# A change to a kernel

A Trainium2 kernel in raw Bass. Each change is traced through the code before it is run; then its result is given, and at the end why.

## The inputs

The reference program's inputs, by name, type and shape:

~~~text
x: float32 [8, 256, 256]
ctx_1024: float32 [8, 77, 256]
L0_attn_mem: float32 [64, 256]
L0_attn_wq: float32 [256, 256]
L0_attn_wk: float32 [256, 256]
L0_attn_wv: float32 [256, 256]
L0_attn_wo: float32 [256, 256]
L0_attn_w1: float32 [1024, 256]
L0_attn_b1: float32 [1024]
L0_attn_w2: float32 [256, 1024]
L0_attn_b2: float32 [256]
L0_attn_lin1: float32 [256, 256]
L0_attn_lin2: float32 [256, 256]
L0_attn_alpha: float32 []
L0_attn_theta: float32 []
L0_xattn_Wq: float32 [256, 256]
L0_xattn_bq: float32 [256]
L0_xattn_Wk: float32 [256, 256]
L0_xattn_bk: float32 [256]
L0_xattn_Wv: float32 [256, 256]
L0_xattn_bv: float32 [256]
L0_xattn_Wo: float32 [256, 256]
L0_xattn_bo: float32 [256]
L0_ffn_router_w: float32 [256, 8]
L0_ffn_router_b: float32 [8]
L0_ffn_routed_w1: float32 [8, 256, 128]
L0_ffn_routed_w3: float32 [8, 256, 128]
L0_ffn_routed_w2: float32 [8, 128, 256]
L0_ffn_shared_w1: float32 [2, 256, 128]
L0_ffn_shared_w3: float32 [2, 256, 128]
L0_ffn_shared_w2: float32 [2, 128, 256]
L1_attn_q_proj: float32 [16, 256, 16]
L1_attn_k_proj: float32 [16, 256, 16]
L1_attn_v_proj: float32 [16, 256, 16]
L1_attn_q_bias: float32 [16, 1, 16]
L1_attn_k_bias: float32 [16, 1, 16]
L1_attn_v_bias: float32 [16, 1, 16]
L1_attn_ln1_g: float32 [256]
L1_attn_ln1_b: float32 [256]
L1_attn_ln2_g: float32 [256]
L1_attn_ln2_b: float32 [256]
L1_attn_ff1_w: float32 [256, 512]
L1_attn_ff1_b: float32 [512]
L1_attn_ff2_w: float32 [512, 256]
L1_attn_ff2_b: float32 [256]
L1_xattn_Wq1: float32 [16, 256, 16]
L1_xattn_bq1: float32 [16, 16]
L1_xattn_Wk1: float32 [16, 256, 16]
L1_xattn_bk1: float32 [16, 16]
L1_xattn_Wv1: float32 [16, 256, 16]
L1_xattn_bv1: float32 [16, 16]
L1_xattn_Wo1: float32 [256, 256]
L1_xattn_bo1: float32 [256]
L1_xattn_Wq2: float32 [16, 256, 16]
L1_xattn_bq2: float32 [16, 16]
L1_xattn_Wk2: float32 [16, 256, 16]
L1_xattn_bk2: float32 [16, 16]
L1_xattn_Wv2: float32 [16, 256, 16]
L1_xattn_bv2: float32 [16, 16]
L1_xattn_Wo2: float32 [256, 256]
L1_xattn_bo2: float32 [256]
L1_ffn_kernel: bfloat16 [256, 256]
L1_ffn_input_scale: float32 [1]
L1_ffn_kernel_scale: float32 [1]
L1_ffn_bias: bfloat16 [256]
L2_attn_w_qkv: float32 [192, 256]
L2_attn_w_out: float32 [256, 64]
L2_xattn_Wq: float32 [256, 256]
L2_xattn_bq: float32 [256]
L2_xattn_Wk: float32 [256, 256]
L2_xattn_bk: float32 [256]
L2_xattn_Wv: float32 [256, 256]
L2_xattn_bv: float32 [256]
L2_xattn_Wo: float32 [256, 256]
L2_xattn_bo: float32 [256]
L2_ffn_gamma_x: float32 [256]
L2_ffn_gamma_slot: float32 [256]
L2_ffn_slot_embeds: float32 [8, 128, 256]
L2_ffn_w1: float32 [256, 1024]
L2_ffn_w2: float32 [1024, 256]
L3_attn_Wa: float32 [256, 256]
L3_attn_ba: float32 [256]
L3_attn_Wb: float32 [256, 256]
L3_attn_bb: float32 [256]
L3_attn_Wc: float32 [256, 256]
L3_attn_bc: float32 [256]
L3_attn_gamma: float32 [256]
L3_attn_beta: float32 [256]
L3_attn_h0: float32 [1, 256]
L3_xattn_fm_w: float32 [16, 16]
L3_xattn_fm_b: float32 [16]
L3_xattn_fc_w: float32 [256, 512]
L3_xattn_fc_b: float32 [256]
L3_ffn_cn_w1: float32 [256, 256]
L3_ffn_cn_b1: float32 [256]
L3_ffn_cn_w2: float32 [256, 128]
L3_ffn_cn_b2: float32 [128]
L3_ffn_cn_w3: float32 [128, 64]
L3_ffn_cn_b3: float32 [64]
L3_ffn_cn_w4: float32 [64, 1]
L3_ffn_cn_b4: float32 [1]
L3_ffn_gc_w1: float32 [256, 128]
L3_ffn_gc_b1: float32 [128]
L3_ffn_gc_w2: float32 [128, 64]
L3_ffn_gc_b2: float32 [64]
L3_ffn_gc_w3: float32 [64, 1]
L3_ffn_gc_b3: float32 [1]
L3_ffn_adaptive_range: float32 [1]
~~~

## The kernel

This version passes the check below. Parts that the changes do not touch are left out, as marked.

~~~python
from contextlib import ExitStack
import concourse.bass as bass
from concourse import mybir
F32 = mybir.dt.float32
BF16 = mybir.dt.bfloat16
U32 = mybir.dt.uint32
I32 = mybir.dt.int32
ALU = mybir.AluOpType
ACT = mybir.ActivationFunctionType
AX = mybir.AxisListType.X
P = 128
B, SEQ, D = 8, 256, 256
# ... lines 13 to 29 left out
PACKS = {
# ... lines 31 to 34 left out
    "L1_attn": [("wq", KC * H * PAD), ("wk", KC * H * PAD), ("wv", KC * H * VW), ("ff1", KC * FF),
# ... lines 36 to 47 left out
ROWS = {
# ... lines 49 to 51 left out
    "L1_attn": [("bv", H * VW), ("ff2b", D)],
# ... lines 53 to 59 left out
SPREAD = {"L1_attn": ["ln1_g", "ln1_b", "ln2_g", "ln2_b"]}
# ... lines 61 to 73 left out
    at, out = 0, {}
# ... lines 75 to 80 left out
class SignalPool:
    def __init__(self, nc, ctx):
        self.nc, self.ctx, self.sems, self.raised, self.own = nc, ctx, {}, {}, {}
    def called(self, stage, name):
        if name in COMMON:
            return name
        own = self.own.setdefault(stage, {})
# ... lines 88 to 94 left out
class Signals:
    def __init__(self, pool, stage, trips, lanes, ahead=(), **per):
        self.stage, self.trips, self.lanes, self.per = stage, trips, lanes, per
        at = {n: pool.called(stage, n) for n in per}
        self.sems = {n: pool.lanes(at[n], lanes) for n in per}
        self.before = [(sem, value) for n in ("done", "zT") if n in pool.sems
                       for sem, value in zip(pool.sems[n], pool.raised[n]) if value]
        self.base = {n: list(pool.raised[at[n]]) for n in per}
        for n, k in per.items():
            for lane in range(lanes):
                pool.raised[at[n]][lane] += trips * k + (n in ahead)
        self.ends = [pool.raised["done"][lane] for lane in (0, 1)]
    def up(self, name, lane=0):
        return self.sems[name][lane], 1
    def at(self, name, lane, trip, n):
        k = self.per[name]
        assert n <= k, (self.stage, name, n, k)
        return self.sems[name][lane], trip * k + (self.base[name][lane] + n)
class Chain:
    def __init__(self, eng, sig, lane, trip):
        self.eng, self.sig, self.lane, self.trip, self.n = eng, sig, lane, trip, 0
# ... lines 116 to 119 left out
    def close(self):
        assert self.n == self.sig.per["dve_step"], (self.sig.stage, self.n)
# ... lines 122 to 126 left out
        self.tensor, self.size, self.at = tensor, size, 0
# ... lines 128 to 142 left out
def enter(k, eng, sig):
    for sem, value in sig.before:
        eng.wait_ge(sem, value)
    sem, value = k.loaded[sig.stage]
# ... lines 147 to 150 left out
def x_of(k, trip, lane, lanes=2):
# ... lines 152 to 156 left out
def w_of(k, stage, name, rows=None):
    at, n = k.pack[stage][name]
    ap = k.slot[stage][:, at:at + n]
    return ap if rows is None else ap.rearrange("p (r n) -> p r n", r=rows)
def row_of(k, stage, name):
    at, n = k.rows[stage][name]
    return k.rowslot[stage][0:1, at:at + n]
def spread_of(k, stage, name):
    at, n = k.spread[stage][name]
    return k.slot[stage][:, at:at + n]
def col_of(k, name, c=0, parts=P):
    at, _ = k.colpos[name]
# ... lines 169 to 173 left out
    at, n = k.maskpos[name]
# ... lines 175 to 179 left out
    link(dve.tensor_scalar(y.bitcast(I32), v.bitcast(I32), -0.5, RSQRT_GUESS, ALU.mult, ALU.add))
    for _ in range(3):
        link(dve.scalar_tensor_tensor(t, y, -0.5, y, ALU.mult, ALU.mult))
        link(dve.tensor_tensor(t, t, v, ALU.mult))
        link(dve.scalar_tensor_tensor(y, t, 1.5, y, ALU.add, ALU.mult))
def layernorm(k, ch, src, dst, st):
    v = k.nc.vector
    for t in (0, 1):
        ins = v.bn_stats(st[:, 6 * t:6 * t + 6], src[:, t, :])
    ch.link(ins)
    hold(k, ch.eng, "vector")
    for t in (0, 1):
        ins = v.bn_aggr(st[:, 12 + 2 * t:14 + 2 * t], st[:, 6 * t:6 * t + 6])
    ch.link(ins)
    ch.link(v.tensor_scalar(st[:, 16:18], st[:, 13:16:2], LN_EPS, None, ALU.add))
    rsqrt(k, ch.link, st[:, 18:20], st[:, 16:18], st[:, 20:22])
    for t in (0, 1):
        ins = v.tensor_scalar(dst[:, t, :], src[:, t, :], st[:, 12 + 2 * t:13 + 2 * t], st[:, 18 + t:19 + t],
# ... lines 198 to 204 stand in the diff
    dve.wait_ge(*sig.at("done", lane, trip, 0))
    hold(k, dve, "vector")
    for t in (0, 1):
        k.nc.vector.bn_stats(k.stats[:, bass.ds((tile + t) * 6, 6)], k.xs[:, bass.ds(tile + t, 1), :].squeeze(1))
def norms_vector(k, dve, s):
    v = k.nc.vector
    ch = Chain(dve, s.sig, 0, 0)
    hold(k, dve, "vector")
    of = lambda t: k.stats[:, 6 * (SPARE + t):6 * (SPARE + t + 1)]
    for t in range(TILES - s.fresh, TILES):
        ins = v.bn_stats(of(t), k.xs[:, SPARE + t, :])
    ch.link(ins)
    hold(k, dve, "vector")
    for t in range(TILES):
        ins = v.bn_aggr(k.norm[:, t, :], of(t))
    ch.link(ins)
    ch.link(v.tensor_scalar(k.var, k.norm[:, 0:TILES, 1:2].rearrange("p t o -> p (t o)"), LN_EPS, None, ALU.add))
    rsqrt(k, ch.link, k.rstd[:, 0:TILES], k.var, k.newton)
# ... lines 223 to 227 left out
        ins = k.nc.vector.tensor_scalar(dst[:, t, :], x[:, t, :], norm[:, t, 0:1], rstd[:, t:t + 1], ALU.subtract,
                                        ALU.mult)
# ... lines 230 to 237 left out
    for lane, buf in enumerate(bufs):
        next_z_vector(k, sig, lane, 0, buf)
def later_z_vector(k, dve, sig, bufs, trip):
    for lane, buf in enumerate(bufs):
# ... lines 242 to 253 left out
        ins = k.nc.tensor.matmul(out, lhsT, rhs, start=start and i == 0, stop=i == n - 1)
    if row is not None:
        ins = k.nc.tensor.matmul(out, k.ones[0:1, 0:out.shape[0]], row, start=False, stop=True)
# ... lines 257 to 263 left out
def attention(kind, p="", width=HD, scale=0.25, topk=False):
    return Bag(p=p, rounds=SELF if kind == "self" else CROSS, causal=kind == "self", width=width,
               ones=width < PAD, vw=width + (width < PAD), nk=P if kind == "self" else CTX, scale=scale, topk=topk)
def attention_signals(a):
    n = len(a.rounds)
    per = {"s_ps": 2 * n, "s_sb": 2 * n, "prob": 2 * n}
    if a.topk:
# ... lines 271 to 273 left out
def attention_buffers(c, a, buf):
    nkb = 2 if a.causal else 1
    buf.qT = c.take(HC, SEQ)
    buf.kT = c.take(HC, 4 * (SEQ if a.causal else CTX))
    buf.v = c.take(nkb, H * a.vw)
    buf.s = c.take(4, 512)
    buf.probT = c.take(4, 512)
    buf.raw = c.take(HC, P)
    buf.o = c.take(2, H * a.width)
    if a.width == HD:
        buf.oT = buf.raw.rearrange("p c q -> p (c q)").rearrange("p (c q) -> p c q", c=H * HD // P)
    else:
        buf.oT = c.take(H * a.width // P, SEQ)
    buf.m, buf.rec, buf.sums = c.take(H), c.take(H), c.take(H)
    if a.topk:
        buf.left = c.take(4, 512)
        buf.top = c.take(H, 4 * 8)
# ... lines 291 to 293 left out
def scores_tensor(k, pe, sig, lane, trip, a, buf, r, banks_):
# ... lines 295 to 301 left out
    for b in banks_:
# ... lines 303 to 307 left out
        keys = cut(buf.kT[:, c, :], head=4)[:, h0:h0 + n, 0:nkb * a.nk]
# ... lines 309 to 312 left out
        ins = k.nc.tensor.matmul(out, buf.qT[:, c, t * P:(t + 1) * P], keys, start=not a.causal, stop=True,
# ... lines 314 to 320 left out
def max_vector(k, dve, sig, lane, trip, ch, a, buf, r, half, lo):
    v = k.nc.vector
    s_ps, s_sb, at = half_views(k, lane, a, buf, r, lo)
    dve.wait_ge(*sig.at("left" if a.topk else a.p + "s_ps", lane, trip, 2 * r + half + 1))
    if not a.topk:
# ... lines 326 to 343 left out
    s_ps, s_sb, at = half_views(k, lane, a, buf, r, lo)
# ... lines 345 to 357 left out
    s_ps, s_sb, at = half_views(k, lane, a, buf, r, lo)
# ... lines 359 to 363 left out
        ins = k.nc.scalar.activation(s_sb[:, h, :], s_ps[:, h, :], ACT.Exp, scale=a.scale, bias=m)
# ... lines 365 to 368 left out
    k.nc.scalar.activation(s_sb, s_sb, ACT.Exp, scale=a.scale).then_inc(*sig.up(a.p + "prob", lane))
# ... lines 370 to 374 left out
def probs_tensor(k, pe, sig, lane, trip, a, buf, r):
    t, chunks, nkb = a.rounds[r]
    pe.wait_ge(*(sig.at(a.p + "kept", lane, trip, r + 1) if a.topk else sig.at(a.p + "prob", lane, trip, 2 * r + 2)))
# ... lines 378 to 382 left out
def probsT_scalar(k, act, sig, lane, trip, a, buf, r):
# ... lines 384 to 388 left out
    if a.topk:
# ... lines 390 to 419 left out
    at, n = chunks[0], len(chunks)
# ... lines 421 to 424 left out
    pe.wait_ge(*sig.at(a.p + "raw", lane, trip, r + 1))
    for c in a.rounds[r][1]:
        ins = k.nc.tensor.transpose(bank(k, lane, 1)[:, c * P:(c + 1) * P], buf.raw[:, c, :], k.ident[:, :])
    ins.then_inc(*sig.up(a.p + "back_ps", lane))
def outputs_vector(k, dve, sig, lane, trip, ch, a, buf, r):
    v = k.nc.vector
    t, chunks, nkb = a.rounds[r]
    at, n = 4 * chunks[0], 4 * len(chunks)
    e = a.width
    rec = buf.rec[:, 0:n]
    dve.wait_ge(*sig.at(a.p + "back_ps", lane, trip, r + 1))
    view = bank(k, lane, 1).rearrange("p (h e) -> p h e", h=H)[:, at:at + n, :]
    sums = view[:, :, e:e + 1] if a.ones else buf.sums[:, 0:n].unsqueeze(2)
    ch.link(v.reciprocal(rec.unsqueeze(2), sums))
    v.tensor_tensor(buf.o[:, t, at * e:(at + n) * e].rearrange("p (h e) -> p h e", h=n), view[:, :, 0:e],
                    rec.unsqueeze(2).broadcast_to([P, n, e]), ALU.mult).then_inc(*sig.up(a.p + "o", lane))
def attention_units(a):
    n = len(a.rounds)
# ... lines 443 to 451 stand in the diff
            scores_tensor(k, pe, sig, lane, trip, a, buf, r, (2, 3)).then_inc(*sig.up(a.p + "s_ps", lane))
        if before is not None:
            back_tensor(k, pe, sig, lane, trip, a, buf, before)
        if r is not None:
            scores_tensor(k, pe, sig, lane, trip, a, buf, r, (0,))
        if turned is not None:
# ... lines 458 to 464 stand in the diff
        if a.topk and r is not None:
            left_scalar(k, act, sig, lane, trip, a, bufs[lane], r, *HALVES[0])
            shifted_probs_scalar(k, act, sig, lane, trip, a, bufs[lane], r, *HALVES[0])
        elif r is not None:
            probs_scalar(k, act, sig, lane, trip, a, bufs[lane], r, *HALVES[0])
        if turned is not None:
# ... lines 471 to 486 stand in the diff
            shift_vector(k, dve, sig, lane, trip, a, buf, r, *HALVES[0])
        if turned is not None and not a.topk:
            probsT_vector(k, dve, sig, other, trip, a, bufs[other], turned)
        if r is not None:
            max_vector(k, dve, sig, lane, trip, ch, a, buf, r, *HALVES[1])
            if not a.topk:
                shift_vector(k, dve, sig, lane, trip, a, buf, r, *HALVES[1])
def oT_tensor(k, pe, sig, lane, trip, a, buf):
    pe.wait_ge(*sig.at(a.p + "o", lane, trip, len(a.rounds)))
    for c in range(H * a.width // P):
        for t in (0, 1):
            at = (2 * c + t) * P
            ins = k.nc.tensor.transpose(bank(k, lane, 2 + at // 512)[:, at % 512:at % 512 + P],
                                        buf.o[:, t, c * P:(c + 1) * P], k.ident[:, :])
    ins.then_inc(*sig.up(a.p + "oT_ps", lane))
def oT_scalar(k, act, sig, lane, trip, a, buf):
    n = H * a.width // 256
    act.wait_ge(*sig.at(a.p + "oT_ps", lane, trip, 1))
    k.nc.scalar.activation(buf.oT.rearrange("p c t -> p (c t)"), banks(k, lane, 2, n).rearrange("p b f -> p (b f)"),
                           ACT.Copy).then_inc(*sig.up(a.p + "oT", lane))
def out_tensor(k, pe, sig, lane, trip, a, buf, w, row, kc=KC):
    pe.wait_ge(*sig.at(a.p + "oT", lane, trip, 1))
    for t in (0, 1):
        ins = proj_token(k, bank(k, lane, 0)[:, t * D:(t + 1) * D], buf.oT, t * P, w, row, kc)
    ins.then_inc(*sig.up("out_ps", lane))
def residual_vector(k, dve, sig, lane, trip, i=0):
# ... lines 513 to 517 left out
def zT_tensor(k, pe, sig, trip, bufs, at=1):
    for lane, buf in enumerate(bufs):
        pe.wait_ge(*sig.at("z", lane, trip, 1))
        transpose_z_tensor(k, pe, sig, lane, trip, buf.z, bank(k, lane, at)).then_inc(*sig.up("zT_ps", lane))
def zT_scalar(k, act, sig, trip, bufs, at=1):
    for lane, buf in enumerate(bufs):
# ... lines 524 to 528 left out
    bufs = []
    for _ in range(lanes):
        bufs.append(Bag(z=c.take(2, D), zT=c.take(KC, SEQ), st=c.take(22)))
    return c, bufs
def cross_qkv_tensor(k, pe, sig, lane, trip, a, buf, stage, n=""):
    pe.wait_ge(*sig.at("zT" + n.replace("1", ""), lane, trip, 1))
    pe.wait_ge(*sig.at("ctx", lane, trip, 1))
    if n != "2":
        pe.wait_ge(*sig.at("done", lane, trip, 0))
    wq, wk, wv = (w_of(k, stage, w + n, KC) for w in ("wq", "wk", "wv"))
    for c in range(HC):
        proj_feature(k, bank(k, lane, c // 2)[:, c % 2 * SEQ:(c % 2 + 1) * SEQ], wq, buf.zT, c * P, P)
    for c in range(HC):
        proj_feature(k, bank(k, lane, 2)[:, c * P:c * P + CTX], wk, buf.ctxT, c * P, P)
    products(k, bank(k, lane, 3)[0:CTX, 0:H * VW], [(buf.ctxT[:, c, :], wv[:, c, :]) for c in range(KC)],
             row_of(k, stage, "bv" + n)).then_inc(*sig.up(a.p + "qkv_ps", lane))
def q_scalar(k, act, sig, lane, trip, a, buf, bq):
    act.wait_ge(*sig.at(a.p + "qkv_ps", lane, trip, 1))
    for c in range(HC):
        ins = k.nc.scalar.activation(buf.qT[:, c, :], bank(k, lane, c // 2)[:, c % 2 * SEQ:(c % 2 + 1) * SEQ],
                                     ACT.Identity, bias=col_of(k, bq, c))
    ins.then_inc(*sig.up(a.p + "q", lane))
def cross_kv_vector(k, dve, sig, lane, trip, a, buf, bk):
    v = k.nc.vector
    dve.wait_ge(*sig.at(a.p + "qkv_ps", lane, trip, 1))
    at, _ = k.colpos[bk]
    for i in range(4):
        rows = slice(PAD * i, PAD * (i + 1))
# ... lines 557 to 565 stand in the diff
    k.nc.gpsimd.tensor_copy(buf.ctxT, k.ctxT[:, :, bass.ts(trip * 2 + lane, CTX)]).then_inc(*sig.up("ctx", lane))
def xattn_plan(k, stage, topk):
    a = attention("cross", topk=topk)
    c, bufs = lane_buffers(k)
    for buf in bufs:
        buf.ctxT = c.take(KC, CTX)
        attention_buffers(c, a, buf)
    more = {"kept": 2} if topk else {}
    norms = norms_plan(k, stage)
    sig = Signals(k.signals, stage, B // 2, 2, AHEAD, z=1, zT_ps=1, zT=1, ctx=1, qkv_ps=1, q=1, kv=1, oT_ps=1, oT=1,
                  out_ps=1, done=1, dve_step=k.steps[stage], **attention_signals(a), **more)
    return Bag(norms=norms, a=a, bufs=bufs, sig=sig, stage=stage)
def xattn_tensor(k, pe, s):
# ... lines 579 to 587 stand in the diff
        for lane, buf in enumerate(s.bufs):
            out_tensor(k, pe, s.sig, lane, trip, s.a, buf, w_of(k, s.stage, "wo", KC), row_of(k, s.stage, "bo"))
def xattn_scalar(k, act, s):
# ... lines 591 to 614 stand in the diff
        for ch in chains:
            ch.close()
def xattn_gpsimd(k, pool, s):
    enter(k, pool, s.sig)
    with pool.Fori(0, s.sig.trips) as trip:
        for lane, buf in enumerate(s.bufs):
            context_gpsimd(k, pool, s.sig, lane, trip, buf)
def memory_plan(k):
    c = Carve(k.arena, k.arena_size)
    buf = Bag(zT_all=c.take(KC, B * SEQ + MEM), z_all=c.take((TILES + 1) * D), swa_all=c.take((TILES + 1) * D),
              kT_mem=c.take(KC, MEM), v_mem=c.take(SH * SVW), dw1=c.take(KC, HID), dw2=c.take(HID // P, D),
              db1=c.take(HID // P), db2=c.take(D), keep=c.take(1))
    start = c.at
    def window_buffers():
        s = c.take(4, SEQ)
        return Bag(z=c.take(2, D), zT=c.take(KC, SEQ), qT=c.take(KC, SEQ), kT=c.take(KC, SEQ), v=c.take(2, SH * SVW),
                   s=s, probT=c.take(2, 512), o=s[:, 0, :], oT=s[:, 1, :].rearrange("p (c q) -> p c q", c=KC),
                   m=c.take(8))
    def gradient_buffers():
# ... lines 634 to 641 left out
        c.at = start
# ... lines 643 to 659 left out
    sig = lambda trips, lanes, **per: Signals(k.signals, "L0_attn", trips, lanes, **per)
    norms = norms_plan(k, "L0_attn")
    return Bag(
        buf=buf, norms=norms, first=sig(1, 2, done=1),
# ... lines 664 to 669 left out
class WindowTile:
    def __init__(self, k, shared, buf, t):
        self.t = t
        if t == "mem":
            self.rows, self.mask, self.q = MEM, "swam", slice(0, MEM)
            self.keys = [(shared.kT_mem, slice(0, MEM), MEM, shared.v_mem)]
        elif t == 0:
            self.rows, self.mask, self.q = P, "swa0", slice(0, P)
            self.keys = [(shared.kT_mem, slice(0, MEM), MEM, shared.v_mem), (buf.kT, slice(0, P), P, buf.v[:, 0, :])]
        else:
            self.rows, self.mask, self.q = P, "swa1", slice(P, SEQ)
            self.keys = [(buf.kT, slice(0, P), P, buf.v[:, 0, :]), (buf.kT, slice(P, SEQ), P, buf.v[:, 1, :])]
        self.nk = sum(n for _, _, n, _ in self.keys)
# ... lines 683 to 702 left out
        ins = products(k, bank(k, lane, 3 - 3 * t)[0:min(n, P), 0:SH * SVW],
                       [(zT[:, c, t * P:t * P + min(n, P)], wv[:, c, :]) for c in range(KC)],
                       row_of(k, "L0_attn", "v1"))
    ins.then_inc(*sig.up("qkv_ps", lane))
def window_scores_tensor(k, pe, sig, lane, buf, trip, r, w):
# ... lines 708 to 717 left out
    for c in (0, 1):
        for i in (0, 1):
            at = c * SEQ
            half = slice(SD_ * i, SD_ * (i + 1))
            for kT, cols, nk, _ in w.keys:
                ins = mm(bank(k, lane, 1 + i)[0:w.rows, at:at + nk], buf.qT[half, c, w.q], kT[half, c, cols],
# ... lines 724 to 726 left out
def window_probs_tensor(k, pe, sig, lane, buf, trip, r, w):
    pe.wait_ge(*sig.at("prob", lane, trip, r + 1))
    hold(k, pe, "tensor")
    for c in (0, 1):
        for i in (0, 1):
            at = 0
            for kb, (_, _, nk, _) in enumerate(w.keys):
# ... lines 734 to 738 left out
def window_outputs_tensor(k, pe, sig, lane, buf, trip, r, w):
    pe.wait_ge(*sig.at("probT_a", lane, trip, r + 1))
    for c in (0, 1):
        for i in (0, 1):
            h = 2 * c + i
            for kb, (_, _, nk, v) in enumerate(w.keys):
                s = 2 * c + kb
                ins = k.nc.tensor.matmul(bank(k, lane, 1)[0:w.rows, h * SVW:(h + 1) * SVW],
                                         buf.probT[0:nk, i, s * P:s * P + w.rows], v[0:nk, h * SVW:(h + 1) * SVW],
                                         start=kb == 0, stop=kb == len(w.keys) - 1)
# ... lines 749 to 752 left out
        ins = k.nc.tensor.transpose(bank(k, lane, 2)[:, c * P:c * P + w.rows], buf.o[0:w.rows, c * P:(c + 1) * P],
                                    k.ident[0:w.rows, 0:w.rows])
# ... lines 755 to 762 left out
def window_tensor(k, pe, sig, shared, bufs, trip, mem=False):
# ... lines 764 to 766 left out
        for lane, buf in lanes:
            window_zT_tensor(k, pe, sig, lane, buf, trip)
    for lane, buf in lanes:
# ... lines 770 to 775 left out
def window_scalar(k, act, sig, shared, bufs, trip, mem=False):
# ... lines 777 to 780 left out
        for lane, buf in lanes:
            act.wait_ge(*sig.at("zT_ps", lane, trip, 1))
            a(buf.zT.rearrange("p c t -> p (c t)"), bank(k, lane, 0), ACT.Copy).then_inc(*sig.up("zT", lane))
    for lane, buf in lanes:
# ... lines 785 to 788 left out
    for r in range(len(tiles[0])):
        for lane, buf in lanes:
# ... lines 791 to 793 left out
        for lane, buf in lanes:
            w = tiles[lane][r]
            act.wait_ge(*sig.at("probT_ps", lane, trip, r + 1))
            for kb, (_, _, nk, _) in enumerate(w.keys):
# ... lines 798 to 800 left out
        for lane, buf in lanes:
# ... lines 802 to 805 left out
def window_vector(k, dve, sig, shared, bufs, trip, mem=False):
# ... lines 807 to 809 left out
    chains = [Chain(dve, sig, lane, trip) for lane, _ in lanes]
    n, rows = (MEM, MEM) if mem else (SEQ, P)
    if not mem:
        for lane, buf in lanes:
            ln_vector(k, dve, sig, lane, trip, buf)
    for lane, buf in lanes:
        dve.wait_ge(*sig.at("qkv_ps", lane, trip, 1))
        kT, vv = (shared.kT_mem, shared.v_mem.unsqueeze(1)) if mem else (buf.kT, buf.v)
        v.tensor_copy(kT[:, :, 0:n], bank(k, lane, 2).rearrange("p (c q) -> p c q", c=KC)[:, :, 0:n])
# ... lines 819 to 822 left out
        for lane, buf in lanes:
# ... lines 824 to 830 left out
        for lane, buf in lanes:
# ... lines 832 to 838 left out
        for lane, buf in lanes:
# ... lines 840 to 848 left out
    for lane, buf in lanes:
# ... lines 850 to 855 left out
    for lane, buf in enumerate(bufs):
        pool.wait_ge(*sig.at("zT", lane, trip, 1))
        hold(k, pool, "gpsimd")
        at = trip * 2 + lane
# ... lines 860 to 864 left out
        ins = products(k, bank(k, lane, i)[0:rows, :],
                       [(g.zT[:, c, 0:rows], w_of(k, "L0_attn", "w1T", KC)[:, c, i * 512:(i + 1) * 512])
                        for c in range(KC)], row_of(k, "L0_attn", "b1")[:, i * 512:(i + 1) * 512])
# ... lines 868 to 871 left out
        ins = k.nc.tensor.transpose(bank(k, lane, 2 + c // 4)[:, c % 4 * P:c % 4 * P + rows],
                                    g.a[0:rows, c * P:(c + 1) * P], k.ident[0:rows, 0:rows])
# ... lines 874 to 882 left out
        ins = k.nc.tensor.transpose(bank(k, lane, 1)[:, c * P:c * P + rows], g.e[0:rows, c * P:(c + 1) * P],
                                    k.ident[0:rows, 0:rows])
# ... lines 885 to 888 left out
        ins = products(k, bank(k, lane, 2 + i)[0:rows, :],
                       [(g.eT[:, c, 0:rows], w_of(k, "L0_attn", "w2", KC)[:, c, i * 512:(i + 1) * 512])
                        for c in range(KC)])
# ... lines 892 to 895 left out
        ins = k.nc.tensor.matmul(bank(k, lane, c // 2)[:, c % 2 * D:(c % 2 + 1) * D], g.a[0:rows, c * P:(c + 1) * P],
                                 g.e[0:rows, :])
# ... lines 898 to 914 left out
        for lane, g in enumerate(grads):
# ... lines 916 to 919 left out
    for lane, g in lanes:
# ... lines 921 to 923 left out
    for lane, g in lanes:
# ... lines 925 to 927 left out
    for lane, g in lanes:
# ... lines 929 to 931 left out
def grad_vector(k, dve, sig, shared, grads, trip, rows, mem=False):
    v = k.nc.vector
    lanes = list(enumerate(grads))
    chains = [Chain(dve, sig, lane, trip) for lane, _ in lanes]
# ... lines 936 to 941 left out
    for lane, g in lanes:
# ... lines 943 to 945 left out
    for lane, g in lanes:
# ... lines 947 to 951 left out
    for lane, g in lanes:
# ... lines 953 to 961 left out
    for lane, g in lanes:
# ... lines 963 to 965 left out
    for lane, g in lanes:
# ... lines 967 to 969 left out
    for lane, g in lanes:
# ... lines 971 to 973 left out
    for lane, g in lanes:
# ... lines 975 to 979 left out
def grad_gpsimd(k, pool, sig, shared, grads, trip, rows, mem=False):
    copy = k.nc.gpsimd.tensor_copy
    for lane, g in enumerate(grads):
# ... lines 983 to 996 left out
    at, n = k.colpos["L0_attn_b1"]
# ... lines 998 to 1002 left out
        ins = v.tensor_scalar(grad, grad, theta[0:parts], None, ALU.mult)
# ... lines 1004 to 1006 left out
        ins = v.scalar_tensor_tensor(grad, p, keep[0:parts], grad, ALU.mult, ALU.subtract)
# ... lines 1008 to 1019 left out
        ins = proj_token(k, bank(k, lane, 1)[:, t * D:(t + 1) * D], m.aT, t * P, shared.dw2, shared.db2[0:1, :],
                         HID // P)
# ... lines 1022 to 1030 left out
        ins = proj_token(k, bank(k, lane, 3)[:, t * D:(t + 1) * D], m.omT, t * P, w_of(k, "L0_attn", "lin2", KC))
# ... lines 1032 to 1120 left out
def L0_attn_vector(k, dve, s, x_loaded, const_loaded, n_const):
# ... lines 1122 to 1128 left out
    norms_vector(k, dve, s.norms)
# ... lines 1130 to 1157 left out
def experts_plan(k):
# ... lines 1159 to 1163 left out
    norms = norms_plan(k, "L0_ffn")
    sig = Signals(k.signals, "L0_ffn", B // 2, 2, z=1, zT_ps=1, zT=1, router_ps=1, logit=1, gate=1, h_ps=E_ALL,
                  th=E_ALL, aT=E_ALL, out_ps=E_ROUTED + 1, added=E_ROUTED, done=1, dve_step=k.steps["L0_ffn"])
    return Bag(bufs=bufs, norms=norms, sig=sig)
# ... lines 1168 to 1270 left out
def L0_ffn_vector(k, dve, s):
    enter(k, dve, s.sig)
    norms_vector(k, dve, s.norms)
# ... lines 1274 to 1297 left out
def self_qk_tensor(k, pe, sig, lane, trip, a, buf, stage, left, n=""):
    pe.wait_ge(*sig.at("zT", lane, trip, 1))
    pe.wait_ge(*sig.at(left, lane, trip, 0))
    for i, w in enumerate((w_of(k, stage, "wq" + n, KC), w_of(k, stage, "wk" + n, KC))):
# ... lines 1302 to 1305 left out
def self_v_tensor(k, pe, sig, lane, trip, a, buf, stage, n=""):
    pe.wait_ge(*sig.at(a.p + "q", lane, trip, 1))
    for t in (0, 1):
        ins = proj_token(k, bank(k, lane, t)[:, 0:H * VW], buf.zT, t * P, w_of(k, stage, "wv" + n, KC),
                         row_of(k, stage, "bv" + n))
    ins.then_inc(*sig.up(a.p + "v_ps", lane))
def self_kv_vector(k, dve, sig, lane, trip, a, buf, bk):
# ... lines 1313 to 1315 left out
    for i in range(4):
        rows = slice(PAD * i, PAD * (i + 1))
        src = banks(k, lane, 2, 2)[rows].rearrange("p b f -> p (b f)").rearrange("p (c f) -> p c f", c=HC)
        v.tensor_tensor(buf.kT[rows, :, i * SEQ:(i + 1) * SEQ], src,
# ... lines 1320 to 1322 left out
def block_plan(k):
# ... lines 1324 to 1329 left out
    norms = norms_plan(k, "L1_attn")
    sig = Signals(k.signals, "L1_attn", B // 2, 2, AHEAD, z=1, zT_ps=1, zT=1, qkv_ps=1, q=1, v_ps=1, kv=1, x1=1, x1T_ps=1,
                  x1T=1, f_ps=1, f=1, out_ps=1, taken=1, done=1, dve_step=k.steps["L1_attn"], **attention_signals(a))
    return Bag(norms=norms, a=a, bufs=bufs, sig=sig)
def L1_attn_tensor(k, pe, s):
    sig, st = s.sig, "L1_attn"
    enter(k, pe, sig)
    zT_tensor(k, pe, sig, 0, s.bufs, 2)
    with pe.Fori(0, sig.trips) as trip:
# ... lines 1339 to 1342 left out
        attention_tensor(k, pe, sig, trip, s.a, s.bufs)
# ... lines 1344 to 1359 left out
def L1_attn_scalar(k, act, s):
# ... lines 1361 to 1363 left out
    with act.Fori(0, sig.trips) as trip:
        for lane, buf in enumerate(s.bufs):
            q_scalar(k, act, sig, lane, trip, s.a, buf, "L1_attn_bq")
        attention_scalar(k, act, sig, trip, s.a, s.bufs)
        for lane, buf in enumerate(s.bufs):
            act.wait_ge(*sig.at("x1T_ps", lane, trip, 1))
            k.nc.scalar.activation(buf.x1T.rearrange("p c t -> p (c t)"), bank(k, lane, 2), ACT.Copy)\
                .then_inc(*sig.up("x1T", lane))
        for lane, buf in enumerate(s.bufs):
            act.wait_ge(*sig.at("f_ps", lane, trip, 1))
            for c in range(FF // P):
                ins = k.nc.scalar.activation(buf.f[:, c, :],
                                             bank(k, lane, c // 2)[:, c % 2 * SEQ:(c % 2 + 1) * SEQ], ACT.Relu,
                                             bias=col_of(k, "L1_attn_ff1b", c))
            ins.then_inc(*sig.up("f", lane))
        zT_scalar(k, act, sig, trip + 1, s.bufs, 2)
def gained_ln_vector(k, ch, src, dst, st, gain, shift):
    v = k.nc.vector
    ch.link(layernorm(k, ch, src, dst, st))
    ch.link(v.tensor_tensor(dst, dst, gain.unsqueeze(1).broadcast_to([P, 2, D]), ALU.mult))
    return v.tensor_tensor(dst, dst, shift.unsqueeze(1).broadcast_to([P, 2, D]), ALU.add)
def L1_attn_vector(k, dve, s):
    v, sig = k.nc.vector, s.sig
# ... lines 1387 to 1394 stand in the diff
            stats_vector(k, dve, sig, lane, trip)
        for lane, buf in enumerate(s.bufs):
            self_kv_vector(k, dve, sig, lane, trip, s.a, buf, "L1_attn_bk")
        attention_vector(k, dve, sig, trip, chains, s.a, s.bufs)
        for lane, buf in enumerate(s.bufs):
            ch = chains[lane]
            dve.wait_ge(*sig.at("o", lane, trip, len(s.a.rounds)))
            ch.link(v.tensor_tensor(buf.z, buf.z, buf.o, ALU.add))
            gained_ln_vector(k, ch, buf.z, buf.x1, buf.st, g1, b1).then_inc(*sig.up("x1", lane))
        later_z_vector(k, dve, sig, s.bufs, trip)
        for lane, buf in enumerate(s.bufs):
            ch = chains[lane]
            y = buf.o
            dve.wait_ge(*sig.at("out_ps", lane, trip, 1))
            ch.link(v.tensor_tensor(buf.x1, buf.x1, bank(k, lane, 3).rearrange("p (t d) -> p t d", t=2), ALU.add))
            dve.sem_inc(*sig.up("taken", lane))
            ch.link(gained_ln_vector(k, ch, buf.x1, y, buf.st, g2, b2))
            x = x_of(k, trip, lane)
            v.tensor_tensor(x, x, y, ALU.add).then_inc(*sig.up("done", lane))
            ch.close()
def two_attentions_plan(k):
    a, b = attention("self"), attention("cross", p="c_")
    c, bufs = lane_buffers(k)
    for buf in bufs:
        attention_buffers(c, a, buf)
        buf.second = Bag(zT=buf.zT, ctxT=c.take(KC, CTX), qT=buf.qT, kT=c.take(HC, 4 * CTX), v=buf.v, s=buf.s,
                                     probT=buf.probT, raw=buf.raw, o=buf.o, oT=buf.oT, m=buf.m,
                         rec=buf.rec, sums=buf.sums)
        buf.ctxT = buf.second.ctxT
    norms = norms_plan(k, "L1_xattn")
    sig = Signals(k.signals, "L1_xattn", B // 2, 2, AHEAD, z=1, zT_ps=1, zT=1, ctx=1, qkv_ps=1, q=1, v_ps=1, kv=1, oT_ps=1,
                  oT=1, hT_ps=1, zT2=1, c_qkv_ps=1, c_q=1, c_kv=1, c_oT_ps=1, c_oT=1, out_ps=1, done=1,
                  dve_step=k.steps["L1_xattn"], **attention_signals(a), **attention_signals(b))
    return Bag(norms=norms, a=a, b=b, bufs=bufs, seconds=[buf.second for buf in bufs], sig=sig)
def L1_xattn_tensor(k, pe, s):
# ... lines 1430 to 1432 left out
    with pe.Fori(0, sig.trips) as trip:
# ... lines 1434 to 1437 left out
        attention_tensor(k, pe, sig, trip, s.a, s.bufs)
# ... lines 1439 to 1446 left out
        for lane, buf in enumerate(s.seconds):
            cross_qkv_tensor(k, pe, sig, lane, trip, s.b, buf, st, "2")
        attention_tensor(k, pe, sig, trip, s.b, s.seconds)
        for lane, buf in enumerate(s.seconds):
            oT_tensor(k, pe, sig, lane, trip, s.b, buf)
        zT_tensor(k, pe, sig, trip + 1, s.bufs)
        for lane, buf in enumerate(s.seconds):
            out_tensor(k, pe, sig, lane, trip, s.b, buf, w_of(k, st, "wo2", KC), row_of(k, st, "bo2"))
def L1_xattn_scalar(k, act, s):
# ... lines 1456 to 1458 left out
    with act.Fori(0, sig.trips) as trip:
        for lane, buf in enumerate(s.bufs):
            q_scalar(k, act, sig, lane, trip, s.a, buf, "L1_xattn_bq1")
        attention_scalar(k, act, sig, trip, s.a, s.bufs)
        for lane, buf in enumerate(s.bufs):
            oT_scalar(k, act, sig, lane, trip, s.a, buf)
        for lane, buf in enumerate(s.bufs):
            act.wait_ge(*sig.at("hT_ps", lane, trip, 1))
            for c in range(KC):
                ins = k.nc.scalar.activation(buf.zT[:, c, :], bank(k, lane, 0)[:, c * SEQ:(c + 1) * SEQ],
                                             ACT.Identity, bias=col_of(k, "L1_xattn_bo1", c))
            ins.then_inc(*sig.up("zT2", lane))
        for lane, buf in enumerate(s.seconds):
            q_scalar(k, act, sig, lane, trip, s.b, buf, "L1_xattn_bq2")
        attention_scalar(k, act, sig, trip, s.b, s.seconds)
        for lane, buf in enumerate(s.seconds):
            oT_scalar(k, act, sig, lane, trip, s.b, buf)
        zT_scalar(k, act, sig, trip + 1, s.bufs)
def L1_xattn_vector(k, dve, s):
# ... lines 1478 to 1485 stand in the diff
            stats_vector(k, dve, sig, lane, trip)
        for lane, buf in enumerate(s.bufs):
            self_kv_vector(k, dve, sig, lane, trip, s.a, buf, "L1_xattn_bk1")
        attention_vector(k, dve, sig, trip, chains, s.a, s.bufs)
        for lane, buf in enumerate(s.seconds):
            cross_kv_vector(k, dve, sig, lane, trip, s.b, buf, "L1_xattn_bk2")
        attention_vector(k, dve, sig, trip, chains, s.b, s.seconds)
        later_z_vector(k, dve, sig, s.bufs, trip)
        for lane, buf in enumerate(s.bufs):
            residual_vector(k, dve, sig, lane, trip)
            chains[lane].close()
def round_e4m3(k, link, u, power, near, out):
    v = k.nc.vector
    link(v.tensor_scalar(power.bitcast(U32), u.bitcast(U32), 0x7F800000, None, ALU.bitwise_and))
    link(v.tensor_scalar(power, power, 2.0 ** -6, 1.5 * 2.0 ** 20, ALU.max, ALU.mult))
    link(v.tensor_tensor(near, u, power, ALU.add))
    link(v.tensor_tensor(near, near, power, ALU.subtract))
    link(v.tensor_tensor(power, near, near, ALU.mult))
# ... lines 1504 to 1529 left out
def fp8_plan(k):
# ... lines 1531 to 1537 left out
    norms = norms_plan(k, "L1_ffn")
    prep = Signals(k.signals, "L1_ffn", 1, 1, dve_step=k.steps["fp8_prep"], done=1)
    sig = Signals(k.signals, "L1_ffn", B // 2, 2, z=1, zT_ps=1, zT=1, q=1, out_ps=1, done=1,
                  dve_step=k.steps["L1_ffn"])
    return Bag(norms=norms, bufs=bufs, w=w, prep=prep, sig=sig)
# ... lines 1543 to 1559 left out
def L1_ffn_vector(k, dve, s):
    v, sig, w = k.nc.vector, s.sig, s.w
    enter(k, dve, s.prep)
    norms_vector(k, dve, s.norms)
# ... lines 1564 to 1595 left out
def width_one_plan(k):
# ... lines 1597 to 1606 left out
    norms = norms_plan(k, "L2_attn")
    prep = Signals(k.signals, "L2_attn", 1, 2, done=1)
    sig = Signals(k.signals, "L2_attn", B // 2, 2, z=1, zT_ps=1, zT=1, qkv_ps=1, kv=1, parts=1, s_ps=GROUPS,
                  prob=GROUPS, pv_ps=GROUPS, raw=GROUPS // 2, oT=1, out_ps=1, done=1, dve_step=k.steps["L2_attn"])
    moved = Signals(k.signals, "L2_attn", B // 2, 2, rows=ROWS_DMAS * 16, heads=2 * 4 * 16)
    return Bag(norms=norms, bufs=bufs, prob=prob, prep=prep, sig=sig, moved=moved)
# ... lines 1613 to 1720 left out
def L2_attn_vector(k, dve, s):
    v, sig = k.nc.vector, s.sig
    enter(k, dve, s.prep)
    norms_vector(k, dve, s.norms)
# ... lines 1725 to 1770 left out
def slots_plan(k):
# ... lines 1772 to 1781 left out
    norms = norms_plan(k, "L2_ffn")
    prep = Signals(k.signals, "L2_ffn", 1, 1, se=1, seT_ps=1, seT=1, done=1, dve_step=k.steps["slots_prep"])
    sig = Signals(k.signals, "L2_ffn", B, 1, z=1, zT_ps=1, zT=1, lT_ps=1, ex=1, l=1, l_ps=1, cmax=1, comb=1,
                  disp=1, dispT_ps=1, dispT_a=1, dispT_v=1, slots_ps=1, slots=1, combT_ps=1, combT_a=1, combT_v=1,
                  hid_ps=16, hid=16, proc_ps=2, proc=2, out_ps=1, done=1, dve_step=k.steps["L2_ffn"])
    return Bag(norms=norms, buf=buf, prep=prep, sig=sig)
# ... lines 1788 to 2020 left out
def L2_ffn_vector(k, dve, s):
# ... lines 2022 to 2024 left out
    norms_vector(k, dve, s.norms)
# ... lines 2026 to 2034 left out
def scan_plan(k):
# ... lines 2036 to 2041 left out
    norms = norms_plan(k, "L3_attn")
    prep = Signals(k.signals, "L3_attn", 1, 1, done=1)
    sig = Signals(k.signals, "L3_attn", B // 2, 2, z=1, zT_ps=1, zT=1, abc_ps=1, abc=1, o=1, out_ps=1, done=1,
                  dve_step=k.steps["L3_attn"])
    return Bag(norms=norms, bufs=bufs, ones=ones, prep=prep, sig=sig)
# ... lines 2047 to 2085 left out
def L3_attn_vector(k, dve, s):
    v, sig = k.nc.vector, s.sig
    enter(k, dve, s.prep)
    norms_vector(k, dve, s.norms)
# ... lines 2090 to 2127 left out
def features_plan(k):
# ... lines 2129 to 2133 left out
    norms = norms_plan(k, "L3_xattn")
    sig = Signals(k.signals, "L3_xattn", B // 2, 2, AHEAD, z=1, zT_ps=1, zT=1, ctx=1, qkv_ps=1, q=1, kv=1, oT_ps=1, oT=1,
                  out_ps=1, done=1, dve_step=k.steps["L3_xattn"], **attention_signals(a))
    return Bag(norms=norms, a=a, bufs=bufs, sig=sig)
def L3_xattn_tensor(k, pe, s):
# ... lines 2139 to 2142 left out
    with pe.Fori(0, sig.trips) as trip:
        for lane, buf in enumerate(s.bufs):
            pe.wait_ge(*sig.at("zT", lane, trip, 1))
            pe.wait_ge(*sig.at("ctx", lane, trip, 1))
            pe.wait_ge(*sig.at("done", lane, trip, 0))
            for src, n, at in ((buf.zT, SEQ, 0), (buf.ctxT, CTX, 2)):
                for c in range(HC):
                    out = bank(k, lane, c // 2)[:, c % 2 * SEQ:(c % 2 + 1) * SEQ] if at == 0 else \
                        bank(k, lane, 2)[:, c * P:c * P + CTX]
                    for d in range(KC):
                        k.nc.tensor.matmul(out, wf[:, d, c * P:(c + 1) * P], src[:, d, :], start=d == 0, stop=False)
                    k.nc.tensor.matmul(out, bf[:, c * P:(c + 1) * P], k.ones[0:1, 0:n], start=False, stop=True)
            products(k, bank(k, lane, 3)[0:CTX, 0:D], [(buf.ctxT[:, c, :], wv[:, c, :]) for c in range(KC)],
                     row_of(k, st, "bv")).then_inc(*sig.up("qkv_ps", lane))
        attention_tensor(k, pe, sig, trip, s.a, s.bufs)
        for lane, buf in enumerate(s.bufs):
            oT_tensor(k, pe, sig, lane, trip, s.a, buf)
        zT_tensor(k, pe, sig, trip + 1, s.bufs)
        for lane, buf in enumerate(s.bufs):
            out_tensor(k, pe, sig, lane, trip, s.a, buf, w_of(k, st, "fc", 4), row_of(k, st, "fcb"), 4)
def L3_xattn_scalar(k, act, s):
# ... lines 2164 to 2169 stand in the diff
            a(buf.qT.rearrange("p c t -> p (c t)"), banks(k, lane, 0, 2).rearrange("p b f -> p (b f)"), ACT.Exp,
              scale=col_of(k, "sign"))
            for i in range(4):
                rows = slice(PAD * i, PAD * (i + 1))
                a(buf.kT[rows, :, i * CTX:(i + 1) * CTX], cut(bank(k, lane, 2)[rows], chunk=HC)[:, :, 0:CTX],
                  ACT.Exp, scale=col_of(k, "sign")[rows])
            v = buf.v[0:CTX, 0, :].rearrange("p (h e) -> p h e", h=H)
            v_ps = bank(k, lane, 3)[0:CTX, 0:D].rearrange("p (h e) -> p h e", h=H)
            a(v[:, :, 0:HD], v_ps, ACT.Exp)
            a(v[:, :, HD:2 * HD], v_ps, ACT.Exp, scale=-1.0).then_inc(*sig.up("q", lane))
        attention_scalar(k, act, sig, trip, s.a, s.bufs)
        for lane, buf in enumerate(s.bufs):
            oT_scalar(k, act, sig, lane, trip, s.a, buf)
        zT_scalar(k, act, sig, trip + 1, s.bufs)
def L3_xattn_vector(k, dve, s):
# ... lines 2185 to 2192 stand in the diff
            stats_vector(k, dve, sig, lane, trip)
        attention_vector(k, dve, sig, trip, chains, s.a, s.bufs)
        later_z_vector(k, dve, sig, s.bufs, trip)
        for lane, buf in enumerate(s.bufs):
            residual_vector(k, dve, sig, lane, trip)
            chains[lane].close()
CYCLES = 3
GN = 4
def coupling_plan(k):
    c, bufs = lane_buffers(k)
    for buf in bufs:
        buf.o = [buf.z, c.take(2, D)]
        buf.gT, buf.g1, buf.g2, buf.g2b, buf.gf = c.take(KC), c.take(1), c.take(1), c.take(P), c.take(1)
        buf.h1, buf.h2, buf.h3, buf.tf = c.take(KC, SEQ), c.take(SEQ), c.take(SEQ), c.take(2)
        buf.c0, buf.cp, buf.cn = c.take(2), c.take(2), c.take(2)
    w = Bag(half_b=c.take(2), ar=c.take(3), zeros=c.take(P))
    norms = norms_plan(k, "L3_ffn")
    prep = Signals(k.signals, "L3_ffn", 1, 1, done=1)
    sig = Signals(k.signals, "L3_ffn", B // 2, 2, z=1, g_ps=GN, gT=GN, oT_ps=CYCLES, oT=CYCLES,
                  hid_ps=3 * CYCLES, hid=3 * CYCLES, tf_ps=CYCLES, tf=CYCLES, turn=CYCLES, done=1, stored=16,
                  dve_step=k.steps["L3_ffn"])
    return Bag(norms=norms, bufs=bufs, w=w, prep=prep, sig=sig)
# ... lines 2215 to 2302 left out
def L3_ffn_vector(k, dve, s):
    v, sig, w = k.nc.vector, s.sig, s.w
    enter(k, dve, s.prep)
    norms_vector(k, dve, s.norms)
# ... lines 2307 to 2346 left out
STEPS = dict(window_mem=2, window=4, grad_mem=4, grad=3, update=2, memory=2, L0_xattn=34, L0_ffn=20, L1_attn=42,
             L1_xattn=15, fp8_prep=26, L1_ffn=11, L2_attn=9, L2_xattn=6, slots_prep=13, L2_ffn=16, L3_attn=21, L3_xattn=6,
             L3_ffn=7)
def build(nc, a):
    ctx = ExitStack()
    with ctx:
# ... lines 2353 to 2391 left out
        k.signals = SignalPool(nc, ctx)
        k.signals.lanes("done", 2)
# ... lines 2394 to 2408 left out
        s["L1_attn"] = block_plan(k)
# ... lines 2410 to 2467 left out
        def _(pe):
# ... lines 2469 to 2472 left out
            L1_attn_tensor(k, pe, s["L1_attn"])
# ... lines 2474 to 2482 left out
        def _(act):
# ... lines 2484 to 2487 left out
            L1_attn_scalar(k, act, s["L1_attn"])
# ... lines 2489 to 2497 left out
        def _(dve):
# ... lines 2499 to 2501 left out
            L1_attn_vector(k, dve, s["L1_attn"])
# ... lines 2503 to 2511 left out
def layouts(i):
# ... lines 2513 to 2518 left out
    def padded(w):
        out = np.zeros((w.shape[0], H, PAD), f32)
        out[:, :, 0:HD] = w.reshape(w.shape[0], H, HD)
        return out.reshape(w.shape[0], H * PAD)
    def widened(w, heads, e):
        out = np.zeros((w.shape[0], heads, e + 1), f32)
# ... lines 2525 to 2530 left out
    def low(w):
        out = np.zeros((P, w.shape[1]), f32)
# ... lines 2533 to 2552 left out
    put_rows(st, v1=with_ones(np.zeros(D, f32), SH, SD_), b1=g(st, "b1"), b2=g(st, "b2"))
# ... lines 2554 to 2561 left out
    st = "L1_attn"
# ... lines 2563 to 2582 left out
    wf, wv = np.zeros((H, HD, H, 2, HD), f32), np.zeros((H, HD, H, HD), f32)
# ... lines 2584 to 2641 left out
~~~

## The check

Each version is built for the chip and then run in the instruction-level simulator with its race detector on. The run must end, and the outputs must be finite and agree with the reference within bounds. A version can fail by a data race, a semaphore race, a deadlock, NaN or inf, wrong values, a read of memory that it has not written, or a refusal by the build. The simulator fills memory that was never written with NaN and refuses most reads of bytes that still belong to an earlier tile.

## Change 1, to the kernel above

~~~diff
--- before.py
+++ after.py
@@ -198,7 +198,9 @@
                               ALU.subtract, ALU.mult)
     return ins
 def norms_plan(k, stage):
+    narrow_heads = "xattn" in stage or stage == "L1_attn"
     return Bag(sig=Signals(k.signals, stage, 1, 1, dve_step=3 + RSQRT_STEPS),
+               keys=Signals(k.signals, stage, 1, 1, zeros=1) if narrow_heads else None,
                fresh=TILES if stage == "L0_attn" else 2 if stage == "L3_attn" else 4)
 def stats_vector(k, dve, sig, lane, trip, lanes=2):
     tile = trip * (2 * lanes) + (2 * lane + SPARE - 2 * lanes)
@@ -443,9 +445,11 @@
     real = lambda r: r if 0 <= r < n else None
     return [(lane, real(r), real(r - 1), 1 - lane, real(r if lane else r - 1)) for r in range(n + 1) for lane in (0, 1)]
 HALVES = ((0, 2), (1, 0))
-def attention_tensor(k, pe, sig, trip, a, bufs):
+def attention_tensor(k, pe, sig, trip, a, bufs, after_first=None):
     for lane, r, before, other, turned in attention_units(a):
         buf = bufs[lane]
+        if after_first and (lane, r) == (1, 0):
+            after_first()
         if before is not None:
             outputs_tensor(k, pe, sig, lane, trip, a, buf, before)
         if r is not None:
@@ -458,7 +462,7 @@
             probs_tensor(k, pe, sig, other, trip, a, bufs[other], turned)
         if r is not None:
             scores_tensor(k, pe, sig, lane, trip, a, buf, r, (1,)).then_inc(*sig.up(a.p + "s_ps", lane))
-def attention_scalar(k, act, sig, trip, a, bufs):
+def attention_scalar(k, act, sig, trip, a, bufs, after_first=None):
     for lane, r, before, other, turned in attention_units(a):
         if before is not None:
             raw_scalar(k, act, sig, lane, trip, a, bufs[lane], before)
@@ -471,16 +475,20 @@
             probsT_scalar(k, act, sig, other, trip, a, bufs[other], turned)
         if a.topk and r is not None:
             left_scalar(k, act, sig, lane, trip, a, bufs[lane], r, *HALVES[1])
+            if after_first and (lane, r) == (0, 0):
+                after_first()
             shifted_probs_scalar(k, act, sig, lane, trip, a, bufs[lane], r, *HALVES[1])
         elif r is not None:
             probs_scalar(k, act, sig, lane, trip, a, bufs[lane], r, *HALVES[1])
-def attention_vector(k, dve, sig, trip, chains, a, bufs):
+def attention_vector(k, dve, sig, trip, chains, a, bufs, after_first=None):
     for lane, r, before, other, turned in attention_units(a):
         ch, buf = chains[lane], bufs[lane]
         if a.topk and turned is not None:
             topk_vector(k, dve, sig, other, trip, a, bufs[other], turned)
         if r is not None:
             max_vector(k, dve, sig, lane, trip, ch, a, buf, r, *HALVES[0])
+        if after_first and (lane, r) == (0, 0):
+            after_first()
         if before is not None:
             outputs_vector(k, dve, sig, lane, trip, ch, a, buf, before)
         if r is not None and not a.topk:
@@ -557,9 +565,11 @@
         v.tensor_tensor(buf.kT[rows, :, i * CTX:(i + 1) * CTX], cut(bank(k, lane, 2)[rows], chunk=HC)[:, :, 0:CTX],
                         k.cols[rows, at:at + HC].unsqueeze(2).broadcast_to([PAD, HC, CTX]), ALU.add)
     v.tensor_copy(buf.v[0:CTX, 0, :], bank(k, lane, 3)[0:CTX, 0:H * VW]).then_inc(*sig.up(a.p + "kv", lane))
-def keys_vector(k, bufs):
+def keys_vector(k, dve, sig, bufs):
     for buf in bufs:
-        k.nc.vector.memset(buf.kT, 0.0)
+        ins = k.nc.vector.memset(buf.kT, 0.0)
+    ins.then_inc(*sig.up("zeros"))
+    dve.wait_ge(*sig.at("zeros", 0, 0, 1))
 def context_gpsimd(k, pool, sig, lane, trip, buf):
     pool.wait_ge(*sig.at("done", lane, trip, 0))
     hold(k, pool, "gpsimd")
@@ -579,9 +589,11 @@
     enter(k, pe, s.sig)
     zT_tensor(k, pe, s.sig, 0, s.bufs)
     with pe.Fori(0, s.sig.trips) as trip:
-        for lane, buf in enumerate(s.bufs):
-            cross_qkv_tensor(k, pe, s.sig, lane, trip, s.a, buf, s.stage)
-        attention_tensor(k, pe, s.sig, trip, s.a, s.bufs)
+        cross_qkv_tensor(k, pe, s.sig, 0, trip, s.a, s.bufs[0], s.stage)
+        second = lambda: cross_qkv_tensor(k, pe, s.sig, 1, trip, s.a, s.bufs[1], s.stage)
+        if not s.a.topk:
+            second()
+        attention_tensor(k, pe, s.sig, trip, s.a, s.bufs, second if s.a.topk else None)
         for lane, buf in enumerate(s.bufs):
             oT_tensor(k, pe, s.sig, lane, trip, s.a, buf)
         zT_tensor(k, pe, s.sig, trip + 1, s.bufs)
@@ -591,24 +603,28 @@
     enter(k, act, s.sig)
     zT_scalar(k, act, s.sig, 0, s.bufs)
     with act.Fori(0, s.sig.trips) as trip:
-        for lane, buf in enumerate(s.bufs):
-            q_scalar(k, act, s.sig, lane, trip, s.a, buf, s.stage + "_bq")
-        attention_scalar(k, act, s.sig, trip, s.a, s.bufs)
+        q_scalar(k, act, s.sig, 0, trip, s.a, s.bufs[0], s.stage + "_bq")
+        second = lambda: q_scalar(k, act, s.sig, 1, trip, s.a, s.bufs[1], s.stage + "_bq")
+        if not s.a.topk:
+            second()
+        attention_scalar(k, act, s.sig, trip, s.a, s.bufs, second if s.a.topk else None)
         for lane, buf in enumerate(s.bufs):
             oT_scalar(k, act, s.sig, lane, trip, s.a, buf)
         zT_scalar(k, act, s.sig, trip + 1, s.bufs)
 def xattn_vector(k, dve, s):
     enter(k, dve, s.sig)
     norms_vector(k, dve, s.norms)
-    keys_vector(k, s.bufs)
     first_z_vector(k, s.sig, s.bufs)
+    keys_vector(k, dve, s.norms.keys, s.bufs)
     with dve.Fori(0, s.sig.trips) as trip:
         chains = [Chain(dve, s.sig, lane, trip) for lane in (0, 1)]
         for lane in (0, 1):
             stats_vector(k, dve, s.sig, lane, trip)
-        for lane, buf in enumerate(s.bufs):
-            cross_kv_vector(k, dve, s.sig, lane, trip, s.a, buf, s.stage + "_bk")
-        attention_vector(k, dve, s.sig, trip, chains, s.a, s.bufs)
+        cross_kv_vector(k, dve, s.sig, 0, trip, s.a, s.bufs[0], s.stage + "_bk")
+        second = lambda: cross_kv_vector(k, dve, s.sig, 1, trip, s.a, s.bufs[1], s.stage + "_bk")
+        if not s.a.topk:
+            second()
+        attention_vector(k, dve, s.sig, trip, chains, s.a, s.bufs, second if s.a.topk else None)
         later_z_vector(k, dve, s.sig, s.bufs, trip)
         for lane, buf in enumerate(s.bufs):
             residual_vector(k, dve, s.sig, lane, trip)
@@ -1387,8 +1403,8 @@
     g1, b1, g2, b2 = (spread_of(k, "L1_attn", n) for n in SPREAD["L1_attn"])
     enter(k, dve, sig)
     norms_vector(k, dve, s.norms)
-    keys_vector(k, s.bufs)
     first_z_vector(k, sig, s.bufs)
+    keys_vector(k, dve, s.norms.keys, s.bufs)
     with dve.Fori(0, sig.trips) as trip:
         chains = [Chain(dve, sig, lane, trip) for lane in (0, 1)]
         for lane in (0, 1):
@@ -1478,8 +1494,8 @@
     sig = s.sig
     enter(k, dve, sig)
     norms_vector(k, dve, s.norms)
-    keys_vector(k, s.bufs + s.seconds)
     first_z_vector(k, sig, s.bufs)
+    keys_vector(k, dve, s.norms.keys, s.bufs + s.seconds)
     with dve.Fori(0, sig.trips) as trip:
         chains = [Chain(dve, sig, lane, trip) for lane in (0, 1)]
         for lane in (0, 1):
@@ -2164,6 +2180,7 @@
     sig, a = s.sig, k.nc.scalar.activation
     enter(k, act, sig)
     zT_scalar(k, act, sig, 0, s.bufs)
+    act.wait_ge(*s.norms.keys.at("zeros", 0, 0, 1))
     with act.Fori(0, sig.trips) as trip:
         for lane, buf in enumerate(s.bufs):
             act.wait_ge(*sig.at("qkv_ps", lane, trip, 1))
@@ -2185,8 +2202,8 @@
     sig = s.sig
     enter(k, dve, sig)
     norms_vector(k, dve, s.norms)
-    keys_vector(k, s.bufs)
     first_z_vector(k, sig, s.bufs)
+    keys_vector(k, dve, s.norms.keys, s.bufs)
     with dve.Fori(0, sig.trips) as trip:
         chains = [Chain(dve, sig, lane, trip) for lane in (0, 1)]
         for lane in (0, 1):
~~~

### Trace

1. The hunks in order:
- `norms_plan`: new `keys` Signals with `zeros=1`, one trip, one lane, for the xattn stages and L1_attn.
- `attention_tensor`, `attention_scalar`, `attention_vector`: new hook `after_first`.
- `keys_vector`: last kT memset raises `zeros`, and DVE waits for it.
- `xattn_tensor`, `xattn_scalar`, `xattn_vector`: lane 1's qkv, q and kv work goes into the hook when `topk`. This touches lane 1 banks 0-3, qT, kT, v.
- `xattn_vector`, L1_attn, L1_xattn, L3_xattn vector: `keys_vector` now follows `first_z_vector`.
- `L3_xattn_scalar`: ACT waits for `zeros` before its loop.

2. Values of `zeros`. `at("zeros", 0, 0, 1)` gives `0 * 1 + (base + 1)`, and the constructor adds `trips * k = 1` to `raised`, `zeros` not needing the ahead extra since this object passes no `ahead`. One increment, `ins.then_inc(*sig.up("zeros"))`, occurs outside the Fori. L1_xattn passes four buffers, but only the last memset carries the increment. Wait and count agree in each stage.

3. Who has `keys`? Calls reach `keys_vector` from `xattn_vector` (L0 and L2 xattn), L1_attn, L1_xattn and L3_xattn. The test `"xattn" in stage or stage == "L1_attn"` covers all five. The other stages hold None and never use it. `self.ends` reads `pool.raised["done"]`, made by `k.signals.lanes("done", 2)` before the plans.

4. Can the reused semaphore behind `zeros` be met by another stage's increments? `called` gives non-COMMON names a per-stage mapping whose body is left out. The base carries the earlier total. DVE raises `zeros` only after `enter`, which waits on every `before` value of `done` and `zT`, both lanes. In the printed stages, waits on stage signals feed `done` or the ahead `zT`. Within the new stage, the ACT wait in L3 is ahead of ACT's q, so ahead of `done`; the DVE waits are ahead of its own `done`. The next user of the semaphore enters after that. No ambiguous meeting appears. The number of semaphores grows by at most one name; the Trainium skill gives 256, and L1_xattn's printed names number a few dozen on two lanes. The pool total cannot be formed.

5. Does moving the memset expose kT? Formerly z's increment came after the memset, so everything behind z was ordered after it. Now PE and ACT may run on z before kT is zeroed. Who writes kT next?
- L0/L2 xattn: `cross_kv_vector` on DVE, behind `dve.wait_ge(*sig.at("zeros", 0, 0, 1))`.
- L1_attn and L1_xattn: `self_kv_vector` and `cross_kv_vector`, also DVE after that wait.
- L3_xattn: ACT, `a(buf.kT[rows, :, i * CTX:(i + 1) * CTX], ...)`. This is the only foreign writer, and it would race. The new line `act.wait_ge(*s.norms.keys.at("zeros", 0, 0, 1))` stands before the loop and orders it.

6. Readers of kT are the score matmuls on PE. Their wait lines are left out; kT's data come through `kv` (or `q` in L3), and both are raised after `zeros` has been waited for. Thus the zero blocks are ordered by the same signal as the data. Only the last memset is counted. The skill's ScalarE/VectorE queues are strict FIFO, and the same pattern of several writes under the last increment stands in `layernorm`. A same-engine RAW is not left to the queue either: the DVE waits on the completion.

7. Is the memset safe against an earlier stage's data? It remains after `enter`, which waits for the earlier stage. `first_z_vector` writes z and reads x, norm and rstd, all outside kT in the printed `Carve` plans. The values for z come from `norms_vector`, whose printed operations link; the removed neighbour memset supplied no wait, so its absence takes none away.

8. Units for topk. Cross rounds give n = 2, matching `kept` 2: (0,0,-,1,-), (1,0,-,0,0), (0,1,0,1,0), (1,1,0,0,1), (0,-,1,1,1), (1,-,1,0,-). PE's hook fires once, at the second unit's start. ACT's and DVE's fire once in the first. So each signal is still raised once per trip per lane: `qkv_ps`, `q`, `kv` for lane 1. Middle trips 1 and 2 and last trip 3 have the same list.

9. Is there a cycle in trip 0? PE: qkv lane 0, then lane 0 scores banks 2,3 (`s_ps` 1), bank 0, bank 1 (`s_ps` 2), then lane 1 qkv. ACT: q lane 0, left half 0 (needs `s_ps` 1), shifted half 0 (needs DVE max half 0), left half 1 (needs `s_ps` 2), q lane 1 (needs lane 1 `qkv_ps`), shifted half 1. DVE: kv lane 0, max half 0 (needs left 1), kv lane 1 (needs lane 1 `qkv_ps`), max half 1 (needs left 2). PE needs nothing from the lane 1 hooks before raising lane 1 `qkv_ps`. ACT has raised left 2 ahead of its hook, so DVE's half 1 finds it; ACT's shifted half 1 then finds the max. The chain closes without a loop.

10. Does PE wait on a late signal inside the hook? It waits for `zT` 1, `ctx` 1 and `done` 0 on lane 1. zT is raised before ACT's loop for trip 0 and at the end of the previous trip later; ctx comes from GpSimd, which waits only on `done`; lane 1 `done` comes from the previous trip's residual. In trip 3 these are `done` base+3, raised in trip 2. After the hook, PE's lane 1 scores need q and kv lane 1, both issued before ACT and DVE want anything from that unit. `probs_tensor` for lane 0 needs `kept` 1, raised by `topk_vector` at DVE's second unit after prob 2. No loop there.

11. Could the delayed lane 1 work overwrite or lose data? PE reads lane 1 zT and ctxT later than before. GpSimd rewrites ctxT only after lane 1 `done`; ACT rewrites zT only after `zT_ps` of trip+1, which PE issues after the attention. qT, kT and v of lane 1 are written after lane 1 `qkv_ps`, raised by PE behind the previous trip's readers; the skill has MATMULs completing in program order.

12. Bank conflicts? ACT reads lane 1 banks 0 and 1 while DVE reads banks 2 and 3, as `q_scalar` and `cross_kv_vector` print. PE's next writes to lane 1 are the scores, behind q and kv. Lane 0's scores live on lane 0 banks. The body of `bank` is left out, but lanes already run concurrently on it. The same argument covers ACT's `left_scalar` against PE's lane 1 qkv.

13. Chain counts: `cross_kv_vector` takes no `ch`, so `close()` still sees the same n. The non-topk path calls `second()` at the old place and passes None.

14. Weighing: the riskiest new access is ACT's kT write in L3_xattn against the moved memset, and it is closed by the added `act.wait_ge` on `zeros`. The interleaving for topk closes by the order left 2, then q lane 1. What remains is the unseen mapping in `called` and the score waits. The forecast is a pass.

Verdict before the run: it passes the check (chance of passing: 87 in 100).

### Result

The version passed the check.

## Why change 1 passed

A near version failed with a data race:

~~~text
RaceCondition: Single-core race (core 0)
WRITE(arena) without proper synchronization with prior op WRITE(arena) which is DVE instruction #5540, but this WRITE is only synchronized with DVE instructions through #5539.
Prior Instruction I-12424 : DVE Memset out=[dt.float32@arena_set+3270:[[27300, 128], [1, 1232]]] mode=Const constant=0 
Current Instruction I-6586 : ACT Activation out=[dt.float32@arena_set+3270:[[27300, 32], [308, 4], [1, 77]]] in=[dt.float32@ps_set+1024:[[4096, 32], [128, 4], [1, 77]], 0, dt.float32@cols_set+76:[[79, 32], [1, 1]], 0] func=ActivationFunctionType.Exp 
~~~

From that version to this one:

~~~diff
--- before.py
+++ after.py
@@ -2181,4 +2181,5 @@
     enter(k, act, sig)
     zT_scalar(k, act, sig, 0, s.bufs)
+    act.wait_ge(*s.norms.keys.at("zeros", 0, 0, 1))
     with act.Fori(0, sig.trips) as trip:
         for lane, buf in enumerate(s.bufs):
~~~

It could most easily have broken in `L3_xattn_scalar`. There ACT, not DVE, writes the data blocks of `kT`: `a(buf.kT[rows, :, i * CTX:(i + 1) * CTX], ...)` with `ACT.Exp`. The zero fill is DVE's `k.nc.vector.memset(buf.kT, 0.0)`, which now follows `first_z_vector`. ACT's path through `z`, `zT_ps`, `zT` and `qkv_ps` therefore covers DVE only up to the z work. DVE's own `dve.wait_ge` on `zeros` holds back DVE alone.

The line that keeps it right is `act.wait_ge(*s.norms.keys.at("zeros", 0, 0, 1))`, placed before ACT's loop. It is the only line the near version lacks.

The near version's message shows both writes at `arena_set+3270`. The memset covers 1232 elements, that is 4 rows of 308. The Exp writes 4 pieces of 77 at a step of 308 on 32 partitions, which is the block for `i` = 0. ACT was ordered with DVE only through #5539, and the memset is #5540. Likely #5539 is the last z instruction.

In the earlier kernel the memset came before the instruction that raises `z`, so the same chain covered it. The rule comes from the message: an overlapping write on another engine needs a wait that reaches the earlier write itself.

The trace in hindsight. The forecast was right. Step 5 decided it: it names ACT as "the only foreign writer, and it would race", which is the pair in the near version's message. One slip: step 6 says "A same-engine RAW", but the DVE memset followed by the kT data write on DVE is a write after a write. The conclusion stands, since DVE waits for `zeros`. The recounted units, `zeros` value and `done` base+3 hold. Steps 4, 6, 10 and 12 rested partly on left-out lines: the body of `called`, the score waits, the `prob` wait and `bank`. The pass settles those doubts for the simulator only; nothing was run on a chip.

To carry over. When a buffer's zero fill is moved behind the increment that used to cover it, list every engine that later writes or reads the buffer and check that each has a wait reaching the fill. A stage that fills the same buffer from a different engine than its sister stages needs its own wait, unless a chain of waits already reaches the fill.
